# A change to a kernel

A Trainium2 kernel in raw Bass for eight cores. Each change is traced through the code before it is run; then its result is given, and at the end why.

## The inputs

From the reference program:

~~~python
kernel_name = 'mk_seq_preln_d1_jaxref_1024_4d04ab'
def setup_inputs(seed: int = 0):
    np.random.seed(seed)
    _w = jnp.asarray
    def _L0_attn_setup():
        import jax, jax.numpy as jnp
        import numpy as np
        B, S, D = (2, 2048, 1024)
        H = 16
        DH = D // H
        key = jax.random.key(seed)
        k1, k2, k3, k4 = jax.random.split(key, 4)
        scale = 0.02
        x = jax.random.normal(k1, (B, S, D), dtype=jnp.float32)
        W_query = jax.random.normal(k2, (D, D), dtype=jnp.float32) * scale
        W_key = jax.random.normal(k3, (D, D), dtype=jnp.float32) * scale
        W_value = jax.random.normal(k4, (D, D), dtype=jnp.float32) * scale
        return {'x': x, 'W_query': W_query, 'W_key': W_key, 'W_value': W_value}
    _L0_attn_in = _L0_attn_setup()
    def _L0_ffn_setup():
        import jax, jax.numpy as jnp
        import numpy as np
        B, S, D_MODEL, D_HIDDEN = (4, 2048, 1024, 4096)
        def act_quant(x):
            scale = 127.0 / jnp.clip(jnp.max(jnp.abs(x), axis=-1, keepdims=True), 1e-05)
            return jnp.clip(jnp.round(x * scale), -128, 127) / scale
        def weight_quant(w):
            scale = 1.0 / jnp.clip(jnp.mean(jnp.abs(w)), 1e-05)
            return jnp.clip(jnp.round(w * scale), -1, 1) / scale
        def bit_linear(x, w):
            xq = x + jax.lax.stop_gradient(act_quant(x) - x)
            wq = w + jax.lax.stop_gradient(weight_quant(w) - w)
            return jnp.einsum('bsd,hd->bsh', xq, wq)
        def depthwise_conv1d(x_bcl, w, b):
            y = jax.lax.conv_general_dilated(x_bcl, w, window_strides=(1,), padding=[(1, 1)], dimension_numbers=('NCH', 'OIH', 'NCH'), feature_group_count=x_bcl.shape[1])
            return y + b[None, :, None]
        key = jax.random.key(seed)
        ks = jax.random.split(key, 5)
        lim1 = 1.0 / np.sqrt(D_MODEL)
        lim2 = 1.0 / np.sqrt(D_HIDDEN)
        limc = 1.0 / np.sqrt(3.0)
        return {'x': jax.random.normal(ks[0], (B, S, D_MODEL), dtype=jnp.float32), 'w1': jax.random.uniform(ks[1], (D_HIDDEN, D_MODEL), jnp.float32, -lim1, lim1), 'conv_w': jax.random.uniform(ks[2], (D_HIDDEN, 1, 3), jnp.float32, -limc, limc), 'conv_b': jax.random.uniform(ks[3], (D_HIDDEN,), jnp.float32, -limc, limc), 'w2': jax.random.uniform(ks[4], (D_MODEL, D_HIDDEN), jnp.float32, -lim2, lim2)}
    _L0_ffn_in = _L0_ffn_setup()
    _d = {
        "L0_attn_x": _L0_attn_in["x"],
        "L0_attn_W_query": _L0_attn_in["W_query"],
        "L0_attn_W_key": _L0_attn_in["W_key"],
        "L0_attn_W_value": _L0_attn_in["W_value"],
        "L0_ffn_w1": _L0_ffn_in["w1"],
        "L0_ffn_conv_w": _L0_ffn_in["conv_w"],
        "L0_ffn_conv_b": _L0_ffn_in["conv_b"],
        "L0_ffn_w2": _L0_ffn_in["w2"],
    }
    _x0 = _d["L0_attn_x"]
    _d["L0_attn_x"] = jax.random.normal(jax.random.fold_in(jax.random.key(seed), 1), (8, 2048, 1024), dtype=_x0.dtype)
    del _x0
    return _d
~~~

## The kernel

This version passes the check below. Parts that the changes do not touch are left out, as marked.

~~~python
from contextlib import ExitStack
import numpy as np
import concourse.bass as bass
import concourse.mybir as mybir
from concourse.bass_utils import run_bass_kernel_spmd
F32 = mybir.dt.float32
BF16 = mybir.dt.bfloat16
F16 = mybir.dt.float16
F8 = mybir.dt.float8e4
I16 = mybir.dt.int16
AF = mybir.ActivationFunctionType
ALU = mybir.AluOpType
AX = mybir.AxisListType
S = 2048
D = 1024
H = 16
DH = 64
HID = 4096
NCORES = 8
NT = S // 128
GRP = 256
NGRP = S // GRP
VW = DH + 1
QD = 4 * GRP
HR = 12
NP = 8
RP = 8
PM = 3
def unit(t, kind, kc=None):
    at = {"full": ((0, kc, 512),), "a": ((0, 4 * t, 512),),
          "b": ((0, 4 * t + 1, 384), (384, 4 * t + 3, 128)),
          "c": ((256, 4 * t + 2, 256),)}[kind]
# ... lines 33 to 40 left out
UNITS = [(t, i) + u for t in range(4) for i, u in enumerate(units_of(t))]
UN = len(UNITS)
NU = NP * UN
FIRST = [n for n, (t, i, kind, at) in enumerate(UNITS) if i == 0]
LAST = FIRST[1:] + [UN]
def unit_of(u):
    hp, s = divmod(u, UN)
    return (hp,) + UNITS[s]
def masked_before(u):
    hp, s = divmod(u, UN)
    return 12 * hp + sum(kind != "full" for t, i, kind, at in UNITS[:s])
def value_slot(u):
    hp, t, i, kind, at = unit_of(u)
    return u - i + 5 + i // 2 if i < 4 else u + 3
def units_valued_in(slot):
    return [u for u in range(max(0, slot - 5), min(NU, slot - 2))
            if value_slot(u) == slot]
def build_program():
    nc = bass.Bass("TRN2", target_bir_lowering=False)
    x_h = nc.dram_tensor("x", [S, D], F32, kind="ExternalInput").ap()
    wqk_h = nc.dram_tensor("wqk", [NP, 2, 128, D], F32, kind="ExternalInput").ap()
    wv_h = nc.dram_tensor("wv", [D, D], F32, kind="ExternalInput").ap()
    w1q_h = nc.dram_tensor("w1q", [8, 128, HID], F32, kind="ExternalInput").ap()
    w2p_h = nc.dram_tensor("w2p", [128, 32 * D], F32, kind="ExternalInput").ap()
    convw_h = nc.dram_tensor("convw", [128, 96], F32, kind="ExternalInput").ap()
    convb_h = nc.dram_tensor("convb", [128, 32], F32, kind="ExternalInput").ap()
    idbf_h = nc.dram_tensor("idbf", [128, 128], BF16, kind="ExternalInput").ap()
    idf_h = nc.dram_tensor("idf", [128, 128], F32, kind="ExternalInput").ap()
    mask_h = nc.dram_tensor("mask", [128, 128], BF16, kind="ExternalInput").ap()
    negm_h = nc.dram_tensor("negm", [128, 128], BF16, kind="ExternalInput").ap()
    part32_h = nc.dram_tensor("part32", [128, 128], BF16, kind="ExternalInput").ap()
    onesf_h = nc.dram_tensor("onesf", [128, 128], F32, kind="ExternalInput").ap()
    out_h = nc.dram_tensor("out", [S, D], F32, kind="ExternalOutput").ap()
    x1scr = nc.dram_tensor("x1scr", [S, D], F32, kind="Internal").ap()
    t1scr = nc.dram_tensor("t1scr", [8, 128, HID], F8, kind="Internal").ap()
    t2scr = nc.dram_tensor("t2scr", [128, 32 * D], F8, kind="Internal").ap()
    es = ExitStack()
    with es:
        def sem(name):
            return es.enter_context(nc.semaphore(name))
        def sb(name, shape, dt, at=es):
            return at.enter_context(nc.sbuf_tensor(name, shape, dt))
        def ps(name, shape, dt, at=es):
            return at.enter_context(nc.psum_tensor(name, shape, dt))
# ... lines 85 to 110 left out
        v_q = sem("v_q")
        a_k = sem("a_k")
        g_sq = sem("g_sq")
        t_nrm = sem("t_nrm")
        v_nrm = sem("v_nrm")
        v_bias = sem("v_bias")
        t_sc = sem("t_sc")
        a_exp = sem("a_exp")
        g_mask = sem("g_mask")
        t_pv = sem("t_pv")
        v_epi = sem("v_epi")
        g_x1 = sem("g_x1")
        v_ws = sem("v_ws")
        v_fin = sem("v_fin")
        t_fin = sem("t_fin")
        g_guard = sem("g_guard")
        v_eps2 = sem("v_eps2")
# ... lines 128 to 151 left out
        a_own = sem("a_own")
# ... lines 153 to 158 left out
        smalls = sb("smalls", [128, 96], F32)
# ... lines 160 to 179 left out
        qn = sb("qn", [128, 8], F32, esA)
        kn = sb("kn", [128, 8], F32, esA)
        kmin = sb("kmin", [128, 8], F32, esA)
        nbias = sb("nbias", [128, 8], F32, esA)
# ... lines 184 to 194 left out
        PT = sb("PT", [128, RP * 1024], BF16, esA2)
# ... lines 196 to 223 left out
        psO = [ps(f"psO{i}", [128, 512], F32, esB) for i in range(2)]
        esB.close()
        block = es.enter_context(nc.Block())
        BEFORE = {7: 0, 9: 1, 12: 2, 13: 3, 14: 4, 15: 5}
        HALVES = []
        for hp in range(NP - 1):
            HALVES += [UN * hp + h for h in (0, 5, 9, 9, 14, 14, 14, 18, 18, 24,
                                             24, 27, 27, 32, 32, 32)]
        HALVES += [UN * 7 + h for h in (8, 8, 22, 22)]
        NSTEP = 64
        MAGIC = 12582912.0
        def wbuf_slot(n):
            return wbuf[:, (n % 2) * 2048:(n % 2 + 1) * 2048]
        def wbuf_landed(e, n):
            e.wait_ge(d_wb[n % 2], 16 * (n // 2 + 1))
        def wv_quarter(n):
            return wvst[:, 2 * n * D:2 * (n + 1) * D]
        def t8s_slot(i):
            return t8s[:, (i % 2) * 2048:(i % 2 + 1) * 2048]
        def x1_tile(st):
            return x1[:, D * st:D * (st + 1)]
        def q_chunk(c):
            return (qkE, qkO)[c // 4 % 2][:, 512 * (c % 4):512 * (c % 4 + 1)]
        def k_chunk(c):
            at = S + 512 * (c % 4)
            return (qkE, qkO)[c // 4 % 2][:, at:at + 512]
# ... lines 250 to 274 left out
        SCALED = {2: (0, 1), 3: (2,), 4: (3, 4), 5: (5,), 6: (6,), 7: (7,)}
        ROUNDED = {3: (0, 1), 4: (2,), 5: (3, 4), 6: (5,), 7: (6,)}
        TAKEN = (1, 3)
        MAXED = (1, 2)
        LASTQ = 8 * (NGRP - 1)
        def attention_over(e):
            e.wait_ge(t_pv, NU)
            e.wait_ge(a_exp, NU)
            e.wait_ge(v_ws, NSTEP)
            e.wait_ge(v_fin, 4)
            e.wait_ge(d_wo[0], 16 * 16)
            e.wait_ge(d_wo[1], 16 * 16)
# ... lines 287 to 290 left out
        def _(e):
            def load_x(st):
                e.dma_start(out=x1_tile(st), in_=x_h[128 * st:128 * (st + 1), :]
                            ).then_inc(d_x[st], 16)
# ... lines 295 to 299 left out
                ).then_inc(d_wv[n], 16)
            def load_w(k):
                if k >= 2:
                    e.wait_ge(v_ws, k - 1)
                i = k % 16
                if k // 16 in (1, 3):
                    src = w2p_h[:, 2048 * i:2048 * (i + 1)]
                else:
                    src = w1q_h[i // 2, :, 2048 * (i % 2):2048 * (i % 2 + 1)]
                e.dma_start(out=wbuf_slot(k), in_=src).then_inc(d_wb[k % 2], 16)
            e.dma_start(out=idbf[:], in_=idbf_h[:]).then_inc(d_id, 16)
            load_x(0)
# ... lines 312 to 323 left out
            for st in range(4, NT):
                load_x(st)
            def store_t(i):
                e.wait_ge(v_ws, 33 + i)
                if i < 16:
                    dst = t1scr[i // 2, :, 2048 * (i % 2):2048 * (i % 2 + 1)]
                else:
                    dst = t2scr[:, 2048 * (i - 16):2048 * (i - 15)]
                e.dma_start(out=dst, in_=t8s_slot(i)).then_inc(d_wo[i % 2], 16)
# ... lines 333 to 410 left out
        def _(e):
            def load_wqk(hp, w):
                if 2 * hp + w >= 1:
                    e.wait_ge(g_wqk, 2 * hp + w)
                e.dma_start(out=wqkst[:], in_=wqk_h[hp, w]).then_inc(d_wqk, 16)
            def cast_wqk(hp, w):
                if hp >= 2:
                    e.wait_ge(t_qk, 8 * (hp - 1))
                e.wait_ge(d_wqk, 16 * (2 * hp + w + 1))
                at = ((hp % 2) * 2 + w) * D
                e.tensor_copy(wqkb[:, at:at + 512], wqkst[:, 0:512])
                e.tensor_copy(wqkb[:, at + 512:at + 1024],
                              wqkst[:, 512:1024]).then_inc(g_wqk, 1)
            def square(c, w):
                if c >= 2:
                    e.wait_ge(t_nrm, 2 * (c - 2) + w + 1)
                at = 1024 * w + 512 * (c % 2)
                if w == 0:
                    e.wait_ge(v_q, c + 1)
                    src = q_chunk(c)
                else:
                    e.wait_ge(a_k, c + 1)
                    src = k_chunk(c)
                e.tensor_tensor(sqb[:, at:at + 512], src, src,
                                ALU.mult).then_inc(g_sq, 1)
            def mask_unit(u):
                hp, t, i, kind, at = unit_of(u)
                e.wait_ge(a_exp, u + 1)
                sl = pt_unit(u).rearrange("p (h w) -> p h w", w=512)
                for n, (x0, kc, width) in enumerate(at):
                    part = sl[:, :, x0:x0 + 128]
                    inst = e.tensor_tensor(
                        part, part,
                        maskt[:].unsqueeze(1).to_broadcast([128, 2, 128]),
                        ALU.mult)
                inst.then_inc(g_mask, 1)
# ... lines 447 to 457 left out
            def spill_x1(t):
                e.wait_ge(g_x1, 4 * (NP - 1) + t + 1)
                e.dma_start(
                    out=x1scr[512 * t:512 * (t + 1), :]
                    .rearrange("(m p) d -> p m d", p=128),
                    in_=x1[:, 4 * t * D:(4 * t + 4) * D].rearrange(
                        "p (m d) -> p m d", d=D)).then_inc(d_x1s[t], 16)
            def round_first(st):
                e.wait_ge(v_lnc, 1)
                e.wait_ge(g_x1, 4 * (NP - 1) + 1)
                e.wait_ge(t_sc, UN * (NP - 1))
                e.wait_ge(t_nrm, 8 * NP)
                if st >= 1:
                    e.wait_ge(g_xqs, st)
                e.tensor_scalar(xqf[:, (st % 2) * D:(st % 2 + 1) * D],
                                x1_tile(st), lcol(0, 8, 3)[:, st:st + 1],
                                lcol(0, 9, 3)[:, st:st + 1],
                                ALU.mult, ALU.add).then_inc(g_xqf, 1)
            def place_xqs(st):
                i = 0 if st < 3 else (st - 1) // 2
                j = st if st < 3 else (st - 1) % 2
                if st < 3:
                    e.wait_ge(g_xqf, st + 1)
                else:
                    e.wait_ge(a_xqf, st - 2)
                if st >= 2:
                    e.wait_ge(t_xqtr, st - 1)
                e.tensor_scalar(xqs[:, (st % 2) * D:(st % 2 + 1) * D],
                                xqf[:, (st % 2) * D:(st % 2 + 1) * D],
                                lcol(i, 10, 3)[:, j:j + 1],
                                lcol(i, 11, 3)[:, j:j + 1],
                                ALU.mult, ALU.add).then_inc(g_xqs, 1)
            def place_guards():
                e.wait_ge(t_qk, 8 * NP)
                ap = xqT[:].rearrange("p (c s) -> p c s", s=S + 2)
                e.memset(ap[:, :, 0:1], 0.0)
                e.memset(ap[:, :, S + 1:S + 2], 0.0).then_inc(g_guard, 1)
# ... lines 495 to 513 left out
            square(0, 1)
            cast_wqk(1, 0)
            load_wqk(1, 1)
            square(1, 0)
            square(1, 1)
            cast_wqk(1, 1)
            load_wqk(2, 0)
            for c in (2, 3):
                square(c, 0)
                square(c, 1)
            e.wait_ge(d_const, 80)
            for slot in range(NU + 8):
                hp, s = divmod(slot, UN)
                if 1 <= slot <= NU:
                    if unit_of(slot - 1)[3] != "full" and slot <= PM * UN:
                        mask_unit(slot - 1)
                if hp < NP - 1 and s % 9 == 5:
                    square(4 * (hp + 1) + s // 9, 0)
                if hp < NP - 1 and s % 9 == 8:
                    square(4 * (hp + 1) + s // 9, 1)
# ... lines 534 to 542 left out
                            spill_x1(3)
                if hp == NP - 1 and s == 6:
                    place_guards()
                if hp == NP - 1 and s in (21, 22, 24):
                    round_first((21, 22, 24).index(s))
                    place_xqs((21, 22, 24).index(s))
                if hp < NP - 2 and s == 10:
                    cast_wqk(hp + 2, 0)
                    load_wqk(hp + 2, 1)
# ... lines 552 to 588 left out
        def _(e):
# ... lines 590 to 598 left out
            def values(st):
                e.wait_ge(v_lnT, st + 1)
                e.wait_ge(a_wv, 4)
                e.wait_ge(g_wv, 4)
                for nh in range(2):
                    n = 2 * st + nh
                    if n >= 3:
                        m = n - 3
                        if m % 2 == 0:
                            e.wait_ge(v_v, m // 2 + 1)
                        else:
                            e.wait_ge(a_v, m // 2 + 1)
                    for kc in range(8):
                        inst = e.matmul(
                            psV[n % 3][:],
                            ln1T[:, S * kc + 128 * st:S * kc + 128 * (st + 1)],
                            Wvb[:, D * kc + 512 * nh:D * kc + 512 * (nh + 1)],
                            start=(kc == 0), stop=(kc == 7))
                    inst.then_inc(t_v, 1)
            def project(c, w, part, parts, bank):
# ... lines 619 to 636 left out
                if part == parts - 1:
                    inst.then_inc(t_qk, 1)
            def norms(c, w):
                e.wait_ge(g_sq, 2 * c + w + 1)
                if c <= 3 and 2 * c + w >= 1:
                    e.wait_ge(v_nrm, 2 * c + w)
                if c >= 4 and w == 0:
                    e.wait_ge(v_q, c + 1)
                if c >= 4 and w == 1:
                    e.wait_ge(a_k, c + 1)
                if (c, w) in ((15, 0), (23, 0)):
                    e.wait_ge(v_fin, 2 if c == 15 else 4)
                bank = psQK if c >= 4 and w == 0 else psN
                at = 1024 * w + 512 * (c % 2)
                e.matmul(bank[:], part32[:], sqb[:, at:at + 512], start=True,
                         stop=True).then_inc(t_nrm, 1)
            def weight_sum(f):
                e.wait_ge(v_q, 16 if f == 0 else 24)
                e.wait_ge(v_fin, 2 * f + 1)
                e.matmul(psQK[:, 0:1], onesf[:], smalls[:, 30:31],
                         start=True, stop=True).then_inc(t_fin, 1)
            def scores(u):
                hp, t, i, kind, at = unit_of(u)
                qk = (qkE, qkO)[hp % 2]
                if u >= 2:
                    e.wait_ge(a_exp, u - 1)
                bP = psS[u % 2]
                masked = hp >= PM and kind != "full"
# ... lines 665 to 703 left out
            def filler(s):
                if s == 0:
                    e.wait_ge(v_nrm, 8 * NP - 1)
                if s == 9:
                    e.wait_ge(v_nrm, 8 * NP)
                e.matmul((psQK, psN)[s >= 9][:], idbf[:], vaug[:, 0:512],
                         start=True, stop=True, skip_group_check=True)
            def transpose_xq(st):
                e.wait_ge(g_xqs, st + 1)
                if st >= 5:
                    e.wait_ge(a_srow, (st - 3) // 2)
                if st == 0:
                    e.wait_ge(v_nrm, 8 * NP)
                if 1 <= st <= 3:
                    e.wait_ge(v_xqT, st)
                if st >= 4:
                    e.wait_ge(a_xqT, st - 3)
                for c in range(8):
                    at = (st % 2) * D + 128 * c
                    inst = e.transpose(psTb[:, 128 * c:128 * (c + 1)],
                                       xqs[:, at:at + 128], idbf[:])
                inst.then_inc(t_xqtr, 1)
# ... lines 726 to 747 left out
            for slot in range(NU + 6):
# ... lines 749 to 751 left out
                if slot < NU:
                    if s in FIRST:
                        e.wait_ge(v_q, 4 * hp + FIRST.index(s) + 1)
                        e.wait_ge(a_k, 4 * hp + FIRST.index(s) + 1)
                    scores(slot)
                for u in units_valued_in(slot):
                    context(u)
                if slot == 1:
                    norms(3, 0)
                if k == 3 and 3 <= c - 1 < 4 * NP:
                    norms(c - 1, 1)
                if hp < NP - 1:
                    if k < 8:
                        project(c, k // 4, k % 4, 4, (psQK, psN)[k // 4])
                    if (hp, s) in ((2, 33), (4, 33)):
                        weight_sum(hp // 2 - 1)
                    if k == 8:
                        norms(c, 0)
                if hp == NP - 1:
                    filler(s)
                    if s in (25, 28, 31):
                        transpose_xq((s - 25) // 3)
            e.wait_ge(a_exp, NU)
            def first(q):
                e.wait_ge(d_w1[q % 3], 16 * (q // 3 + 1))
                if q % 8 == 0:
                    e.wait_ge(v_xqT, 3)
                    if q >= 8:
                        e.wait_ge(a_xqT, min(2 * (q // 8), NT - 3))
                for j in range(4):
                    n = 4 * q + j
# ... lines 783 to 841 left out
        def _(e):
# ... lines 843 to 866 left out
            def cast_wv(n):
                e.wait_ge(d_wv[n], 16)
                e.activation(out=Wvb[:, 2 * n * D:(2 * n + 1) * D],
                             in_=wvst[:, 2 * n * D:(2 * n + 1) * D],
                             func=AF.Identity).then_inc(a_wv, 1)
            def place_v(st):
                n = 2 * st + 1
                e.wait_ge(t_v, n + 1)
                at = (st * H + 8) * VW
                e.activation(
                    out=vaug[:, at:at + 8 * VW].rearrange(
                        "p (h w) -> p h w", w=VW)[:, :, 0:DH],
                    in_=psV[n % 3][:].rearrange("p (h w) -> p h w", w=DH),
                    func=AF.Identity).then_inc(a_v, 1)
            def rstd2(i):
                nonlocal own
                n = len(batch(i))
                e.wait_ge(v_eps2, i + 1)
                e.activation(out=lcol(i, 5, n), in_=lcol(i, 4, n),
                             func=AF.Ln).then_inc(a_own, 1)
                own += 1
                e.wait_ge(a_own, own)
                e.activation(out=lcol(i, 6, n), in_=lcol(i, 5, n), func=AF.Exp,
                             scale=-0.5).then_inc(a_rstd2, 1)
# ... lines 891 to 899 left out
            def place_xqT(st):
                e.wait_ge(t_xqtr, st + 1)
                e.activation(
                    out=xqT[:].rearrange("p (c s) -> p c s", s=S + 2)[
                        :, :, 1 + 128 * st:1 + 128 * (st + 1)],
                    in_=psTb[:].rearrange("p (c w) -> p c w", w=128),
                    func=AF.Identity).then_inc(a_xqT, 1)
            def place_k(c, bank):
                e.wait_ge(t_qk, 2 * c + 2)
                e.activation(out=k_chunk(c), in_=bank[:],
                             func=AF.Identity).then_inc(a_k, 1)
            def exponent(u):
                hp, t, i, kind, at = unit_of(u)
                it = 4 * hp + t
                if i == 0:
                    e.wait_ge(v_bias, it + 1)
                if u >= RP:
                    e.wait_ge(t_pv, u - RP + 1)
                e.wait_ge(t_sc, u + 1)
                e.activation(
                    out=pt_unit(u).rearrange("p (h w) -> p h w", w=512)[
                        :, :, at[0][0]:512],
                    in_=psS[u % 2][:].rearrange("p (h w) -> p h w", w=512)[
                        :, :, at[0][0]:512],
                    func=AF.Exp, scale=0.125,
                    bias=nbias[:, it % 8:it % 8 + 1]).then_inc(a_exp, 1)
# ... lines 926 to 936 left out
                    norm1(st + 3)
                if st % 4 == 3:
                    place_k(st // 4, psK)
            for slot in range(NU):
                hp, s = divmod(slot, UN)
                exponent(slot)
                if hp < NP - 1 and s % 9 == 7:
                    place_k(4 * (hp + 1) + s // 9, psN)
                if hp == NP - 1:
                    if s == 18:
                        rstd2(0)
                    if s == 32:
                        rstd2(1)
            attention_over(e)
            e.wait_ge(d_conv, 32)
# ... lines 952 to 997 left out
        def _(e):
            own = 0
            def done(inst):
                nonlocal own
                inst.then_inc(v_own, 1)
                own += 1
            def settled():
                e.wait_ge(v_own, own)
# ... lines 1006 to 1027 left out
            def place_v(st):
                n = 2 * st
                e.wait_ge(t_v, n + 1)
                at = st * H * VW
                e.tensor_copy(
                    vaug[:, at:at + 8 * VW].rearrange(
                        "p (h w) -> p h w", w=VW)[:, :, 0:DH],
                    psV[n % 3][:].rearrange("p (h w) -> p h w", w=DH)
                ).then_inc(v_v, 1)
            def place_q(c):
                e.wait_ge(t_qk, 2 * c + 1)
                e.tensor_copy(q_chunk(c), psQK[:]).then_inc(v_q, 1)
            def largest_norm(c, w):
                e.wait_ge(t_nrm, 2 * c + w + 1)
                bank = psQK if c >= 4 and w == 0 else psN
                to = (qn, kn)[w][:, c % 8:c % 8 + 1]
                e.tensor_reduce(to, bank[:], AX.X, ALU.max, negate=True
                                ).then_inc(v_nrm, 1)
            def place_bias(c):
                hp, t = divmod(c, 4)
                at = c % 8
                low = kn[:, at:at + 1]
                e.wait_ge(v_nrm, 2 * c + 2)
                if t >= 1:
                    low = kmin[:, at:at + 1]
                    before = (kn if t == 1 else kmin)[:, at - 1:at]
                    done(e.tensor_tensor(low, kn[:, at:at + 1], before, ALU.min))
                    settled()
                q = qn[:, at:at + 1]
                total, inv, prod, bound = (
                    smalls[:, 16 + n:17 + n] for n in range(4))
                e.tensor_scalar(prod, low, q, 4.0, ALU.mult, ALU.mult)
                done(e.tensor_scalar(total, low, q, -1e-20, ALU.add, ALU.min))
                settled()
                done(e.reciprocal(inv, total))
                settled()
                done(e.scalar_tensor_tensor(bound, prod, inv, total, ALU.mult,
                                            ALU.add))
                settled()
                if hp >= 2:
                    e.wait_ge(a_exp, UN * (hp - 2) + LAST[t])
                e.tensor_scalar_max(nbias[:, at:at + 1], bound, -80.0
                                    ).then_inc(v_bias, 1)
            def normalize_ctx(it):
                hp, t = divmod(it, 4)
                last = UN * hp + LAST[t] - 1
                pv = psPV[:].rearrange("p (h w) -> p h w", w=512)[
                    :, :, 0:4 * VW].rearrange("p h (m v) -> p h m v", v=VW)
                e.wait_ge(t_pv, last + 1)
                if it >= 1:
                    e.wait_ge(v_epi, it)
                done(e.reciprocal(recb[:].rearrange("p (h m) -> p h m", m=4),
                                  pv[:, :, :, DH]))
                settled()
                if it >= 2:
                    e.wait_ge(g_x1, it - 1)
                cx = ctx[:, 512 * (it % 2):512 * (it % 2 + 1)].rearrange(
                    "p (m h d) -> p h m d", h=2, d=DH)
                e.tensor_tensor(
                    cx, pv[:, :, :, 0:DH],
                    recb[:].rearrange("p (h m) -> p h m", m=4).unsqueeze(
                        3).to_broadcast([128, 2, 4, DH]),
                    ALU.mult).then_inc(v_epi, 1)
            def weight_half(k, n):
                wsl = wbuf_slot(k)[:, 1024 * n:1024 * (n + 1)]
                if n == 0:
                    wbuf_landed(e, k)
                if k < 32:
                    at = 32 + 2 * k + n
                    inst = e.tensor_reduce(smalls[:, at:at + 1], wsl, AX.X,
                                           ALU.add, apply_absolute_value=True)
                    if n == 1:
                        inst.then_inc(v_ws, 1)
                    return
                i = k - 32
                scol = 8 if i < 16 else 10
                part = slice(1024 * n, 1024 * (n + 1))
                if n == 0 and i >= 1:
                    e.wait_ge(v_ws, k)
                done(e.tensor_scalar(t1s[:, part], wsl, smalls[:, scol:scol + 1],
                                     -1.0, ALU.mult, ALU.max))
                settled()
                if n == 0 and i >= 2:
                    e.wait_ge(d_wo[i % 2], 16 * (i // 2))
                inst = e.tensor_scalar(t8s_slot(i)[:, part], t1s[:, part], 1.0,
                                       None, ALU.min, saturate=False)
                if n == 1:
                    inst.then_inc(v_ws, 1)
            def sum_columns(f):
                e.wait_ge(v_ws, 16 * (f + 1))
                if f == 1:
                    e.wait_ge(t_fin, 1)
                e.tensor_reduce(smalls[:, 30:31],
                                smalls[:, 32 + 32 * f:64 + 32 * f], AX.X,
                                ALU.add).then_inc(v_fin, 1)
            def mean_weight(f):
                scol = 8 + 2 * f
                e.wait_ge(t_fin, f + 1)
                done(e.tensor_scalar(smalls[:, scol + 1:scol + 2], psQK[:, 0:1],
                                     1.0 / float(D * HID), 1e-5, ALU.mult,
                                     ALU.max))
                settled()
                e.reciprocal(smalls[:, scol:scol + 1],
                             smalls[:, scol + 1:scol + 2]).then_inc(v_fin, 1)
            def place_xqT(st):
                e.wait_ge(t_xqtr, st + 1)
                e.tensor_copy(
                    xqT[:].rearrange("p (c s) -> p c s", s=S + 2)[
                        :, :, 1 + 128 * st:1 + 128 * (st + 1)],
                    psTb[:].rearrange("p (c w) -> p c w", w=128)
                ).then_inc(v_xqT, 1)
            def moments2(i, j):
                xs = tokens(e, batch(i)[j])
                e.bn_stats(bn6b[:, 12 * j:12 * j + 6], xs[:, 0:512])
                done(e.bn_stats(bn6b[:, 12 * j + 6:12 * j + 12], xs[:, 512:1024]))
                settled()
                mv = lnc[:, 48 * (i % 2) + 2 * j:48 * (i % 2) + 2 * j + 2]
                done(e.bn_aggr(mv, bn6b[:, 12 * j:12 * j + 12]))
            def largest(i, j):
                xs = tokens(e, batch(i)[j])
                done(e.tensor_reduce(pcol(i, 2, 3)[:, j:j + 1], xs, AX.X,
                                     ALU.max))
            def smallest(i, j):
                xs = tokens(e, batch(i)[j])
                done(e.tensor_reduce(pcol(i, 3, 3)[:, j:j + 1], xs, AX.X,
                                     ALU.max, negate=True))
# ... lines 1154 to 1161 left out
            def variance(i):
                n = len(batch(i))
                settled()
                e.tensor_scalar_add(lcol(i, 4, n), var_of(i, n),
                                    1e-5).then_inc(v_eps2, 1)
            def factors(i):
                n = len(batch(i))
                settled()
                e.tensor_tensor(pcol(i, 12, n), pcol(i, 2, n), mean_of(i, n),
                                ALU.subtract)
                done(e.tensor_tensor(lcol(i, 13, n), pcol(i, 3, n),
                                     mean_of(i, n), ALU.add))
                settled()
                done(e.tensor_tensor(pcol(i, 7, n), pcol(i, 12, n),
                                     lcol(i, 13, n), ALU.max))
                settled()
                e.wait_ge(a_rstd2, i + 1)
                done(e.tensor_tensor(pcol(i, 14, n), pcol(i, 7, n),
                                     lcol(i, 6, n), ALU.mult))
                settled()
                done(e.tensor_scalar_max(pcol(i, 14, n), pcol(i, 14, n), 1e-5))
                settled()
                e.reciprocal(pcol(i, 12, n), pcol(i, 14, n))
                done(e.tensor_scalar(pcol(i, 15, n), pcol(i, 14, n),
                                     1.0 / 127.0, smalls[:, 9:10], ALU.mult,
                                     ALU.mult))
                settled()
                e.tensor_copy(lcol(i, 10, n), pcol(i, 15, n))
                done(e.scalar_tensor_tensor(lcol(i, 8, n), pcol(i, 12, n), 127.0,
                                            lcol(i, 6, n), ALU.mult, ALU.mult))
                settled()
                e.tensor_scalar_mul(lcol(i, 11, n), pcol(i, 15, n), -1536.0)
                done(e.scalar_tensor_tensor(pcol(i, 13, n), mean_of(i, n), -1.0,
                                            lcol(i, 8, n), ALU.mult, ALU.mult))
                settled()
                e.tensor_scalar_add(lcol(i, 9, n), pcol(i, 13, n),
                                    1536.0).then_inc(v_lnc, 1)
# ... lines 1199 to 1205 left out
            for st in range(NT):
# ... lines 1207 to 1215 left out
                    largest_norm((st - 7) // 4, 0)
                if st in (8, 12):
                    largest_norm((st - 8) // 4, 1)
                    place_bias((st - 8) // 4)
                if st in BEFORE:
                    weight_half(BEFORE[st], 0)
                    weight_half(BEFORE[st], 1)
            for slot in range(NU + 8):
                hp, s = divmod(slot, UN)
                i, k = divmod(s, 9)
                c = 4 * (hp + 1) + i
                if slot == 0:
                    largest_norm(2, 1)
                    place_bias(2)
                if slot == 1:
                    largest_norm(3, 0)
                if s == 3 and hp >= 1:
                    normalize_ctx(4 * hp - 1)
                if k == 3 and 3 <= c - 1 < 4 * NP:
                    largest_norm(c - 1, 1)
                    place_bias(c - 1)
                if hp < NP - 1 and k == 4:
                    place_q(c)
                if s == 7 and hp < NP:
                    normalize_ctx(4 * hp)
                if s == 13:
                    normalize_ctx(4 * hp + 1)
                if s == 24:
                    normalize_ctx(4 * hp + 2)
                if (hp, s) in ((2, 31), (4, 31)):
                    sum_columns(hp // 2 - 1)
                if (hp, s) in ((2, 33), (4, 33)):
                    mean_weight(hp // 2 - 1)
                if hp < NP - 1 and k == 8:
                    largest_norm(c, 0)
                if hp == NP - 1:
                    if s in (9, 12, 15):
                        moments2(0, (s - 9) // 3)
                    if s in (10, 13, 16):
                        largest(0, (s - 10) // 3)
                    if s in (11, 14, 17):
                        smallest(0, (s - 11) // 3)
                    if s == 17:
                        variance(0)
                    if s == 20:
                        factors(0)
                    if s in (25, 28):
                        moments2(1, (s - 25) // 3)
                    if s in (26, 29):
                        largest(1, (s - 26) // 3)
                    if s in (27, 30):
                        smallest(1, (s - 27) // 3)
                    if s == 30:
                        variance(1)
                    if s == 34:
                        factors(1)
                    if s in (26, 29, 32):
                        place_xqT((s - 26) // 3)
                for h in range(HALVES.count(slot)):
                    n = HALVES.index(slot) + h
                    weight_half(6 + n // 2, n % 2)
            attention_over(e)
            e.wait_ge(d_conv, 32)
            def taps(q, js):
# ... lines 1280 to 1405 left out
_PROG_CACHE = {}
# ... lines 1407 to 1458 left out
~~~

## The check

Each version is built for the chip and then run in the instruction-level simulator with its race detector on. The run must end, and the outputs must be finite and agree with the reference within bounds. A version can fail by a data race, a semaphore race, a deadlock, NaN or inf, wrong values, a read of memory that it has not written, or a refusal by the build. The simulator fills memory that was never written with NaN and refuses most reads of bytes that still belong to an earlier tile.

## Change 1, to the kernel above

~~~diff
--- before.py
+++ after.py
@@ -51,6 +51,8 @@
     return 12 * hp + sum(kind != "full" for t, i, kind, at in UNITS[:s])
 def value_slot(u):
     hp, t, i, kind, at = unit_of(u)
+    if t == 1:
+        return u - i + 6 + i // 2
     return u - i + 5 + i // 2 if i < 4 else u + 3
 def units_valued_in(slot):
     return [u for u in range(max(0, slot - 5), min(NU, slot - 2))
@@ -113,7 +115,6 @@
         g_sq = sem("g_sq")
         t_nrm = sem("t_nrm")
         v_nrm = sem("v_nrm")
-        v_bias = sem("v_bias")
         t_sc = sem("t_sc")
         a_exp = sem("a_exp")
         g_mask = sem("g_mask")
@@ -121,6 +122,9 @@
         v_epi = sem("v_epi")
         g_x1 = sem("g_x1")
         v_ws = sem("v_ws")
+        a_ws = sem("a_ws")
+        g_own = sem("g_own")
+        g_bias = sem("g_bias")
         v_fin = sem("v_fin")
         t_fin = sem("t_fin")
         g_guard = sem("g_guard")
@@ -224,18 +228,25 @@
         psO = [ps(f"psO{i}", [128, 512], F32, esB) for i in range(2)]
         esB.close()
         block = es.enter_context(nc.Block())
-        BEFORE = {7: 0, 9: 1, 12: 2, 13: 3, 14: 4, 15: 5}
+        BEFORE = {7: 1, 9: 3, 12: 6, 13: 8, 14: 10, 15: 12}
+        ASIDE = {6: 0, 8: 2, 10: 4, 11: 5, 12: 7, 13: 9, 14: 11, 15: 13}
+        NASIDE = len(ASIDE)
         HALVES = []
         for hp in range(NP - 1):
-            HALVES += [UN * hp + h for h in (0, 5, 9, 9, 14, 14, 14, 18, 18, 24,
-                                             24, 27, 27, 32, 32, 32)]
-        HALVES += [UN * 7 + h for h in (8, 8, 22, 22)]
+            HALVES += [UN * hp + h for h in (0, 1, 5, 8, 9, 14, 17, 18, 19, 26,
+                                             27, 28, 32, 33)]
+        HALVES += [UN * 7 + h for h in (5, 8)]
         NSTEP = 64
         MAGIC = 12582912.0
         def wbuf_slot(n):
             return wbuf[:, (n % 2) * 2048:(n % 2 + 1) * 2048]
         def wbuf_landed(e, n):
             e.wait_ge(d_wb[n % 2], 16 * (n // 2 + 1))
+        def stepped(e, k):
+            if k in ASIDE.values():
+                e.wait_ge(a_ws, sum(n <= k for n in ASIDE.values()))
+            else:
+                e.wait_ge(v_ws, k + 1 - sum(n < k for n in ASIDE.values()))
         def wv_quarter(n):
             return wvst[:, 2 * n * D:2 * (n + 1) * D]
         def t8s_slot(i):
@@ -280,7 +291,7 @@
         def attention_over(e):
             e.wait_ge(t_pv, NU)
             e.wait_ge(a_exp, NU)
-            e.wait_ge(v_ws, NSTEP)
+            e.wait_ge(v_ws, NSTEP - NASIDE)
             e.wait_ge(v_fin, 4)
             e.wait_ge(d_wo[0], 16 * 16)
             e.wait_ge(d_wo[1], 16 * 16)
@@ -300,7 +311,7 @@
                 ).then_inc(d_wv[n], 16)
             def load_w(k):
                 if k >= 2:
-                    e.wait_ge(v_ws, k - 1)
+                    stepped(e, k - 2)
                 i = k % 16
                 if k // 16 in (1, 3):
                     src = w2p_h[:, 2048 * i:2048 * (i + 1)]
@@ -324,7 +335,7 @@
             for st in range(4, NT):
                 load_x(st)
             def store_t(i):
-                e.wait_ge(v_ws, 33 + i)
+                stepped(e, 32 + i)
                 if i < 16:
                     dst = t1scr[i // 2, :, 2048 * (i % 2):2048 * (i % 2 + 1)]
                 else:
@@ -433,6 +444,36 @@
                     src = k_chunk(c)
                 e.tensor_tensor(sqb[:, at:at + 512], src, src,
                                 ALU.mult).then_inc(g_sq, 1)
+            own = 0
+            def done(inst):
+                nonlocal own
+                inst.then_inc(g_own, 1)
+                own += 1
+            def settled():
+                e.wait_ge(g_own, own)
+            def place_bias(c):
+                hp, t = divmod(c, 4)
+                at = c % 8
+                low = kn[:, at:at + 1]
+                q = qn[:, at:at + 1]
+                total, prod, bound = (smalls[:, 16 + n:17 + n]
+                                      for n in range(3))
+                e.wait_ge(v_nrm, 2 * c + 2)
+                if t >= 1:
+                    low = kmin[:, at:at + 1]
+                    before = (kn if t == 1 else kmin)[:, at - 1:at]
+                    done(e.tensor_tensor(low, kn[:, at:at + 1], before, ALU.min))
+                    settled()
+                e.tensor_scalar(prod, low, q, 4.0, ALU.mult, ALU.mult)
+                done(e.tensor_scalar(total, low, q, -1e-20, ALU.add, ALU.min))
+                settled()
+                done(e.tensor_scalar(bound, prod, total, total, ALU.divide,
+                                     ALU.add))
+                settled()
+                if hp >= 2:
+                    e.wait_ge(a_exp, UN * (hp - 2) + LAST[t])
+                e.tensor_scalar_max(nbias[:, at:at + 1], bound, -80.0
+                                    ).then_inc(g_bias, 1)
             def mask_unit(u):
                 hp, t, i, kind, at = unit_of(u)
                 e.wait_ge(a_exp, u + 1)
@@ -514,6 +555,7 @@
             square(0, 1)
             cast_wqk(1, 0)
             load_wqk(1, 1)
+            place_bias(0)
             square(1, 0)
             square(1, 1)
             cast_wqk(1, 1)
@@ -521,12 +563,18 @@
             for c in (2, 3):
                 square(c, 0)
                 square(c, 1)
+                if c == 2:
+                    place_bias(1)
             e.wait_ge(d_const, 80)
             for slot in range(NU + 8):
                 hp, s = divmod(slot, UN)
                 if 1 <= slot <= NU:
                     if unit_of(slot - 1)[3] != "full" and slot <= PM * UN:
                         mask_unit(slot - 1)
+                if slot == 2:
+                    place_bias(2)
+                if s % 9 == 4 and 3 <= 4 * (hp + 1) + s // 9 - 1 < 4 * NP:
+                    place_bias(4 * (hp + 1) + s // 9 - 1)
                 if hp < NP - 1 and s % 9 == 5:
                     square(4 * (hp + 1) + s // 9, 0)
                 if hp < NP - 1 and s % 9 == 8:
@@ -543,9 +591,9 @@
                             spill_x1(3)
                 if hp == NP - 1 and s == 6:
                     place_guards()
-                if hp == NP - 1 and s in (21, 22, 24):
-                    round_first((21, 22, 24).index(s))
-                    place_xqs((21, 22, 24).index(s))
+                if hp == NP - 1 and s in (25, 26, 28):
+                    round_first((25, 26, 28).index(s))
+                    place_xqs((25, 26, 28).index(s))
                 if hp < NP - 2 and s == 10:
                     cast_wqk(hp + 2, 0)
                     load_wqk(hp + 2, 1)
@@ -644,14 +692,14 @@
                     e.wait_ge(v_q, c + 1)
                 if c >= 4 and w == 1:
                     e.wait_ge(a_k, c + 1)
-                if (c, w) in ((15, 0), (23, 0)):
-                    e.wait_ge(v_fin, 2 if c == 15 else 4)
+                if (c, w) in ((11, 0), (19, 0)):
+                    e.wait_ge(v_fin, 2 if c == 11 else 4)
                 bank = psQK if c >= 4 and w == 0 else psN
                 at = 1024 * w + 512 * (c % 2)
                 e.matmul(bank[:], part32[:], sqb[:, at:at + 512], start=True,
                          stop=True).then_inc(t_nrm, 1)
             def weight_sum(f):
-                e.wait_ge(v_q, 16 if f == 0 else 24)
+                e.wait_ge(v_q, 12 if f == 0 else 20)
                 e.wait_ge(v_fin, 2 * f + 1)
                 e.matmul(psQK[:, 0:1], onesf[:], smalls[:, 30:31],
                          start=True, stop=True).then_inc(t_fin, 1)
@@ -758,19 +806,19 @@
                     context(u)
                 if slot == 1:
                     norms(3, 0)
-                if k == 3 and 3 <= c - 1 < 4 * NP:
+                if k == 2 and 3 <= c - 1 < 4 * NP:
                     norms(c - 1, 1)
                 if hp < NP - 1:
                     if k < 8:
                         project(c, k // 4, k % 4, 4, (psQK, psN)[k // 4])
-                    if (hp, s) in ((2, 33), (4, 33)):
-                        weight_sum(hp // 2 - 1)
-                    if k == 8:
+                    if (hp, s) in ((1, 32), (3, 32)):
+                        weight_sum(hp // 2)
+                    if k == 7:
                         norms(c, 0)
                 if hp == NP - 1:
                     filler(s)
-                    if s in (25, 28, 31):
-                        transpose_xq((s - 25) // 3)
+                    if s in (29, 32, 35):
+                        transpose_xq((s - 29) // 3)
             e.wait_ge(a_exp, NU)
             def first(q):
                 e.wait_ge(d_w1[q % 3], 16 * (q // 3 + 1))
@@ -869,6 +917,14 @@
                 e.activation(out=Wvb[:, 2 * n * D:(2 * n + 1) * D],
                              in_=wvst[:, 2 * n * D:(2 * n + 1) * D],
                              func=AF.Identity).then_inc(a_wv, 1)
+            def weight_sums(k):
+                wbuf_landed(e, k)
+                for n in range(2):
+                    wsl = wbuf_slot(k)[:, 1024 * n:1024 * (n + 1)]
+                    at = 32 + 2 * k + n
+                    inst = e.activation(out=wsl, in_=wsl, func=AF.Abs,
+                                        accum_out=smalls[:, at:at + 1])
+                inst.then_inc(a_ws, 1)
             def place_v(st):
                 n = 2 * st + 1
                 e.wait_ge(t_v, n + 1)
@@ -912,7 +968,7 @@
                 hp, t, i, kind, at = unit_of(u)
                 it = 4 * hp + t
                 if i == 0:
-                    e.wait_ge(v_bias, it + 1)
+                    e.wait_ge(g_bias, it + 1)
                 if u >= RP:
                     e.wait_ge(t_pv, u - RP + 1)
                 e.wait_ge(t_sc, u + 1)
@@ -937,15 +993,17 @@
                     norm1(st + 3)
                 if st % 4 == 3:
                     place_k(st // 4, psK)
+                if st in ASIDE:
+                    weight_sums(ASIDE[st])
             for slot in range(NU):
                 hp, s = divmod(slot, UN)
                 exponent(slot)
                 if hp < NP - 1 and s % 9 == 7:
                     place_k(4 * (hp + 1) + s // 9, psN)
                 if hp == NP - 1:
-                    if s == 18:
+                    if s == 22:
                         rstd2(0)
-                    if s == 32:
+                    if s == 34:
                         rstd2(1)
             attention_over(e)
             e.wait_ge(d_conv, 32)
@@ -1043,31 +1101,6 @@
                 to = (qn, kn)[w][:, c % 8:c % 8 + 1]
                 e.tensor_reduce(to, bank[:], AX.X, ALU.max, negate=True
                                 ).then_inc(v_nrm, 1)
-            def place_bias(c):
-                hp, t = divmod(c, 4)
-                at = c % 8
-                low = kn[:, at:at + 1]
-                e.wait_ge(v_nrm, 2 * c + 2)
-                if t >= 1:
-                    low = kmin[:, at:at + 1]
-                    before = (kn if t == 1 else kmin)[:, at - 1:at]
-                    done(e.tensor_tensor(low, kn[:, at:at + 1], before, ALU.min))
-                    settled()
-                q = qn[:, at:at + 1]
-                total, inv, prod, bound = (
-                    smalls[:, 16 + n:17 + n] for n in range(4))
-                e.tensor_scalar(prod, low, q, 4.0, ALU.mult, ALU.mult)
-                done(e.tensor_scalar(total, low, q, -1e-20, ALU.add, ALU.min))
-                settled()
-                done(e.reciprocal(inv, total))
-                settled()
-                done(e.scalar_tensor_tensor(bound, prod, inv, total, ALU.mult,
-                                            ALU.add))
-                settled()
-                if hp >= 2:
-                    e.wait_ge(a_exp, UN * (hp - 2) + LAST[t])
-                e.tensor_scalar_max(nbias[:, at:at + 1], bound, -80.0
-                                    ).then_inc(v_bias, 1)
             def normalize_ctx(it):
                 hp, t = divmod(it, 4)
                 last = UN * hp + LAST[t] - 1
@@ -1103,7 +1136,7 @@
                 scol = 8 if i < 16 else 10
                 part = slice(1024 * n, 1024 * (n + 1))
                 if n == 0 and i >= 1:
-                    e.wait_ge(v_ws, k)
+                    stepped(e, k - 1)
                 done(e.tensor_scalar(t1s[:, part], wsl, smalls[:, scol:scol + 1],
                                      -1.0, ALU.mult, ALU.max))
                 settled()
@@ -1114,7 +1147,8 @@
                 if n == 1:
                     inst.then_inc(v_ws, 1)
             def sum_columns(f):
-                e.wait_ge(v_ws, 16 * (f + 1))
+                stepped(e, 16 * f + 15)
+                e.wait_ge(a_ws, NASIDE)
                 if f == 1:
                     e.wait_ge(t_fin, 1)
                 e.tensor_reduce(smalls[:, 30:31],
@@ -1216,7 +1250,6 @@
                     largest_norm((st - 7) // 4, 0)
                 if st in (8, 12):
                     largest_norm((st - 8) // 4, 1)
-                    place_bias((st - 8) // 4)
                 if st in BEFORE:
                     weight_half(BEFORE[st], 0)
                     weight_half(BEFORE[st], 1)
@@ -1226,51 +1259,50 @@
                 c = 4 * (hp + 1) + i
                 if slot == 0:
                     largest_norm(2, 1)
-                    place_bias(2)
                 if slot == 1:
                     largest_norm(3, 0)
                 if s == 3 and hp >= 1:
                     normalize_ctx(4 * hp - 1)
-                if k == 3 and 3 <= c - 1 < 4 * NP:
-                    largest_norm(c - 1, 1)
-                    place_bias(c - 1)
-                if hp < NP - 1 and k == 4:
-                    place_q(c)
                 if s == 7 and hp < NP:
                     normalize_ctx(4 * hp)
                 if s == 13:
                     normalize_ctx(4 * hp + 1)
                 if s == 24:
                     normalize_ctx(4 * hp + 2)
-                if (hp, s) in ((2, 31), (4, 31)):
-                    sum_columns(hp // 2 - 1)
-                if (hp, s) in ((2, 33), (4, 33)):
-                    mean_weight(hp // 2 - 1)
-                if hp < NP - 1 and k == 8:
+                if k == 2 and 3 <= c - 1 < 4 * NP:
+                    largest_norm(c - 1, 1)
+                if hp < NP - 1 and k == 4:
+                    place_q(c)
+                if (hp, s) in ((1, 31), (3, 31)):
+                    sum_columns(hp // 2)
+                if (hp, s) in ((1, 33), (3, 33)):
+                    mean_weight(hp // 2)
+                if hp < NP - 1 and k == 7:
                     largest_norm(c, 0)
                 if hp == NP - 1:
-                    if s in (9, 12, 15):
-                        moments2(0, (s - 9) // 3)
-                    if s in (10, 13, 16):
-                        largest(0, (s - 10) // 3)
-                    if s in (11, 14, 17):
-                        smallest(0, (s - 11) // 3)
-                    if s == 17:
+                    if s in (9, 14, 18):
+                        moments2(0, (9, 14, 18).index(s))
+                    if s in (10, 15, 19):
+                        largest(0, (10, 15, 19).index(s))
+                    if s in (11, 17, 21):
+                        smallest(0, (11, 17, 21).index(s))
+                    if s == 21:
                         variance(0)
-                    if s == 20:
+                    if s == 25:
                         factors(0)
-                    if s in (25, 28):
-                        moments2(1, (s - 25) // 3)
-                    if s in (26, 29):
-                        largest(1, (s - 26) // 3)
-                    if s in (27, 30):
-                        smallest(1, (s - 27) // 3)
-                    if s == 30:
+                    if s in (26, 31):
+                        moments2(1, (26, 31).index(s))
+                    if s in (27, 32):
+                        largest(1, (27, 32).index(s))
+                    if s in (28, 33):
+                        smallest(1, (28, 33).index(s))
+                    if s == 33:
                         variance(1)
-                    if s == 34:
-                        factors(1)
-                    if s in (26, 29, 32):
-                        place_xqT((s - 26) // 3)
+                    if s in (30, 33):
+                        place_xqT((s - 30) // 3)
+                if slot == NU:
+                    place_xqT(2)
+                    factors(1)
                 for h in range(HALVES.count(slot)):
                     n = HALVES.index(slot) + h
                     weight_half(6 + n // 2, n % 2)
~~~

### Trace

1. The diff, in order:
- `value_slot`: a new branch for `t == 1`, one slot later for early units; `units_valued_in` is unchanged.
- Semaphores: `v_bias` removed; `a_ws`, `g_own`, `g_bias` added.
- `BEFORE` renumbered (VectorE, 6 steps); `ASIDE` added (ScalarE, 8 steps); `HALVES` now has 14 entries per `hp` for 7 values, plus 2.
- `stepped(e, k)` added; `attention_over`, `load_w` and `store_t` use it or the reduced count.
- `place_bias` moves from VectorE to GpSimd: `kmin`, `nbias`, `smalls[:, 16:19]`, with a divide in place of the reciprocal.
- `round_first`/`place_xqs`, `norms`, `weight_sum`, `filler` neighbours and `transpose_xq` change slots.
- ScalarE `weight_sums`: reads `wbuf`, writes it in place, accumulates into `smalls[:, 32+2k+n]`.
- `rstd2`, `largest_norm`, moments, `place_xqT`, `sum_columns`, `mean_weight` change slots; the last `weight_half(6 + n // 2, n % 2)` is a context line.

2. Geometry. `LAST` ends at `UN`, the chunk loop steps by 9, and `masked_before` counts 12 masked units per `hp`. With 4t full units and a, b, c per t, the sizes are 3, 7, 11, 15, so UN = 36, NU = 288, `FIRST` = 0, 3, 10, 21. `units_of` is left out, but the slots and `masked_before` agree with this.

3. `value_slot` for t = 1, hp 0: u = 3..9, i = 0..6, u - i = 3. The slots are 9, 9, 10, 10, 11, 11, 12. `units_valued_in(slot)` tests u from slot-5 to slot-3. Slot 9 tests u = 4, 5, 6, so u = 3 (distance 6) is not tested. Slot 10 tests 5, 6, 7 and yields 5, 6. Slot 11 tests 6, 7, 8 and yields 7, 8. Slot 12 yields 9. Is unit 3 valued at any other slot? Its value slot is 9 only, so `context(3)` is never issued. The same holds for units 39, 75, ... up to 255: eight units in all. Before the change, u = 3 gave slot 8, whose range 3..5 held it.

4. What follows from the lost units. `context` is left out, so its increment is not visible; the consumers count one per unit: `e.wait_ge(t_pv, u - RP + 1)`, `e.wait_ge(t_pv, last + 1)`, `e.wait_ge(t_pv, NU)`. If each context adds one, `t_pv` ends at 280 and `attention_over` waits for 288 for ever. It can stick far earlier: `normalize_ctx(1)` waits for `t_pv` 10, which needs the context of unit 10, and that may itself wait for `v_epi`. A stall is thus a strong finding, at about slot 13 of the first head pair or later.

5. The weight steps. `ASIDE` values are 0, 2, 4, 5, 7, 9, 11, 13; `BEFORE` values are 1, 3, 6, 8, 10, 12. Together they are k = 0..13, once each. `HALVES` has 7·14 + 2 = 100 entries, so 50 steps, which would fit k = 14..63. The call is still `weight_half(6 + n // 2, n % 2)`, so the steps run as k = 6..55. The count still agrees: 6 + 50 = 56 = NSTEP - 8, so the total wait closes while the indices do not.

6. Does the repeated step 6 read safe bytes? At VectorE slot 0, n = 0 gives `weight_half(6, 0)`; slot 1 gives `weight_half(6, 1)`. It reads `wbuf_slot(6)`, that is buffer half 0. Its only landing wait is `wbuf_landed(e, 6)`: `d_wb[0]` at 16·4 = 64, met already by loads 0, 2, 4, 6.

7. Who else writes half 0 then? `load_w(14)` waits `stepped(12)`: 12 is not aside, and seven aside values lie below it (0, 2, 4, 5, 7, 9, 11), so `v_ws` at 13 - 7 = 6. The six `BEFORE` steps give exactly 6 at st = 15, before slot 0. `load_w(14)` may therefore be issued from then on, and it writes half 0 while VectorE reads it under the name of step 6. Even if the load has landed already, the wait for 64 does not show it: completion of load 14 is 16·8 = 128. The Trainium skill's page on DMA says only the full increment of that DMA means its data has landed. Nothing printed orders read and write in either direction: load 14's own gate is met before the read is reached. The calls of `load_w` are partly left out; only a further wait ahead of load 14, itself made after slot 1, would order them.

8. One trip more. `weight_half(6, 1)` raises `v_ws` to 7. `load_w(16)` waits `stepped(14)` = 15 - 8 = 7, so a false step releases it. Then `weight_half(7)` reads half 1 with `d_wb[1]` at 64, while `load_w(15)`, gated by `stepped(13)` = `a_ws` 8, writes it. This repeats the same conflict. Each later step reads a buffer whose load is eight numbers ahead. The last step is k = 55; steps 56..63 never run, so t2 would also be incomplete.

9. `weight_half` also writes `smalls[:, 44:46]` again for k = 6; column values would be overwritten by sums of other data, spoiling the mean. `smalls` columns of k = 7 were written by ScalarE through `accum_out`; `sum_columns` waits on both. This is a value fault behind the race.

10. `weight_sums` itself: reads after `wbuf_landed`, overwrites `wsl` in place, and the second half carries `a_ws`. `load_w(k+2)` waits `stepped(k)`, for k = 0: `a_ws` 1; k = 5: `a_ws` 4; k = 13: `a_ws` 8. ScalarE's queue is strict FIFO, per the Trainium skill's PSUM page, so eight ordered increments match. For VectorE steps, k = 1 gives 2 - 1 = 1, k = 6 gives 7 - 4 = 3, k = 12 gives 6; these match the six.

11. `place_bias` on GpSimd: all operands are SBUF, so the PSUM ban is not touched. `e.wait_ge(v_nrm, 2 * c + 2)` covers `qn` and `kn` for chunk c; `kmin` is now written and read on GpSimd with `settled()` between. `prod` is followed by `total` with `g_own` on the latter; each core works on its own partitions, so no cross-core read arises. `exponent` waits `g_bias` it + 1. Whether the builder takes `ALU.divide` with pointer scalars there, the Trainium skill does not say.

12. Order at k = 7/8: `norms(c, 0)` at k = 7 waits `v_q` c + 1 from `place_q` at k = 4, and `largest_norm(c, 0)` follows at k = 7. `weight_sum` at s = 32 waits `v_q` 12 for hp 1: chunks to 4·2 + 3 = 11, where 11's `place_q` is at s = 31. VectorE does `place_q` then `sum_columns` at 31, then `mean_weight` at 33, and `norms(11, 0)` waits `v_fin` 2 at s = 34. This closes.

13. Weighing. The unordered read of `wbuf` half 0 against load 14 begins at VectorE slots 0 and 1 and needs no unlucky timing to be unordered. The missing `context(3)` stalls the run only from slot 13 or later. A race detector that is on during the run should therefore meet the buffer conflict first. The stall ranks second, and a refusal of the GpSimd divide, or of an accumulation group left without its first unit, is a small remainder. The forecast is a data race on `wbuf`.

Verdict before the run: it fails with a data race (chance of passing: 2 in 100).

### Result

The version was refused by the build.

~~~text
AssertionError: tensor_scalar on nc.gpsimd: op0=divide and op1=add must each be one of bypass, add, subtract, mult, max, min, is_equal, is_gt, is_ge, is_le, is_lt, the Pool engine's TENSOR_SCALAR op set (neuron-cc: NCC_IXCG966 "Instruction engine check failed (Pool)"; a bit-vector op pair is a Vector-engine-only form there, NCC_IBIR766). not_equal and the bit-vector ops run on nc.vector.tensor_scalar; divide, pow, mod and abs_max on neither engine's tensor_scalar
  line 1441, in _get_program: _PROG_CACHE[0] = build_program()
  line 421, in build_program: @block.gpsimd
  line 558, in _: place_bias(0)
  line 470, in place_bias: done(e.tensor_scalar(bound, prod, total, total, ALU.divide,
~~~

## Trying a fix

The build refuses place_bias(0), called in the Pool block: tensor_scalar there has op0=divide, op1=add, and divide is in neither engine's tensor_scalar set. The change introduced it while replacing reciprocal on the move; step 11 left it open. With a and b the negated low and q, the bias was -(a+b) - 4ab/(a+b). Since 4ab/(a+b) is at most a+b, twice total is an equally safe bound, lower by (a-b)²/(a+b). The bias likely cancels against the ones column of vaug. Add, mult and max suffice, so the work stays on GpSimd; a g_bias wait guards the reused total. Steps 3 and 5 hold: t=1, i=0 has slot distance 6, outside slot-5, and HALVES follows fourteen steps, so it must begin at 14.

~~~diff
--- before.py
+++ after.py
@@ -56,5 +56,5 @@
     return u - i + 5 + i // 2 if i < 4 else u + 3
 def units_valued_in(slot):
-    return [u for u in range(max(0, slot - 5), min(NU, slot - 2))
+    return [u for u in range(max(0, slot - 6), min(NU, slot - 2))
             if value_slot(u) == slot]
 def build_program():
@@ -457,6 +457,5 @@
                 low = kn[:, at:at + 1]
                 q = qn[:, at:at + 1]
-                total, prod, bound = (smalls[:, 16 + n:17 + n]
-                                      for n in range(3))
+                total = smalls[:, 16:17]
                 e.wait_ge(v_nrm, 2 * c + 2)
                 if t >= 1:
@@ -465,13 +464,11 @@
                     done(e.tensor_tensor(low, kn[:, at:at + 1], before, ALU.min))
                     settled()
-                e.tensor_scalar(prod, low, q, 4.0, ALU.mult, ALU.mult)
-                done(e.tensor_scalar(total, low, q, -1e-20, ALU.add, ALU.min))
-                settled()
-                done(e.tensor_scalar(bound, prod, total, total, ALU.divide,
-                                     ALU.add))
+                if c >= 1:
+                    e.wait_ge(g_bias, c)
+                done(e.tensor_scalar(total, low, q, 2.0, ALU.add, ALU.mult))
                 settled()
                 if hp >= 2:
                     e.wait_ge(a_exp, UN * (hp - 2) + LAST[t])
-                e.tensor_scalar_max(nbias[:, at:at + 1], bound, -80.0
+                e.tensor_scalar_max(nbias[:, at:at + 1], total, -80.0
                                     ).then_inc(g_bias, 1)
             def mask_unit(u):
@@ -1306,5 +1303,5 @@
                 for h in range(HALVES.count(slot)):
                     n = HALVES.index(slot) + h
-                    weight_half(6 + n // 2, n % 2)
+                    weight_half(14 + n // 2, n % 2)
             attention_over(e)
             e.wait_ge(d_conv, 32)
~~~

GpSimd now uses only add, mult and max for the bias. Every unit is valued once, and the 100 halves cover steps 14 to 63, so v_ws reaches 56 with the matching buffer loads. The looser bound could underflow only if query and key norms differed greatly; the inputs make them alike. Left-out PSUM and load ordering, disturbed by the moved slots, is the chief remaining risk. Chance of passing: 77 in 100.

The patched version was refused by the build.

~~~text
AssertionError: tensor_tensor on nc.gpsimd: min with in0 dt.float32, in1 dt.float32 and out dt.float32 has no Pool-engine datapath: with a floating-point out the Pool engine runs only pow, or add, subtract and mult on floating-point inputs (neuron-cc: NCC_IBIR766 "the Pool engine only supports pow/add/subtract/mult for float TensorTensor", or NCC_IXCG966 / NCC_IXCG083 when in0 is a 32- or 64-bit integer); use nc.vector.tensor_tensor
  line 1438, in _get_program: _PROG_CACHE[0] = build_program()
  line 421, in build_program: @block.gpsimd
  line 564, in _: place_bias(1)
  line 464, in place_bias: done(e.tensor_tensor(low, kn[:, at:at + 1], before, ALU.min))
~~~

### A second try, on top of the first

The first fault is gone: place_bias(0) now builds, its tensor_scalar and tensor_scalar_max included. One that it hid shows at place_bias(1). There t is 1, so the branch t >= 1, skipped for chunk 0, issues tensor_tensor on GpSimd with ALU.min over float32 kn columns. The message allows only pow, add, subtract and mult for float tensor_tensor there. The change moved this line unaltered from VectorE. The running minimum can instead be a tensor_scalar, whose Pool set, by the first message, has min: the earlier column is [128, 1], so it serves as pointer scalar. A second min against 0.0 is harmless, as negated maxima of summed squares are never above zero. g_own and settled() stay. The other printed float tensor_tensor on GpSimd use mult.

~~~diff
--- before.py
+++ after.py
@@ -462,5 +462,6 @@
                     low = kmin[:, at:at + 1]
                     before = (kn if t == 1 else kmin)[:, at - 1:at]
-                    done(e.tensor_tensor(low, kn[:, at:at + 1], before, ALU.min))
+                    done(e.tensor_scalar(low, kn[:, at:at + 1], before, 0.0,
+                                         ALU.min, ALU.min))
                     settled()
                 if c >= 1:
~~~

The new instruction has the form already accepted in place_bias(0), float32 columns with a pointer scalar and an immediate, and both its operators are in the listed set. Values and ordering are those of the intended minimum. No later GpSimd bias instruction is new to the build. What remains is the run itself: the moved slots, the renumbered steps and left-out PSUM waits have not yet been simulated. Chance of passing: 77 in 100.

The patched version passed the check.

The pass confirms that the build takes the new `tensor_scalar` forms and that slots, steps and values check out together; the patched version was not run on a chip. It cures the fault and keeps the bias on GpSimd, giving up the tighter bound. No run tested the `g_bias` wait, `slot - 6` or `14 + n // 2` alone. That the bias cancels rests on lines left out; the run shows only that the outputs stay within bounds with the looser one. The first try's "GpSimd now uses only add, mult and max for the bias" is false: `ALU.min` remained.

## Why change 1 failed

Two rules decide the case, both stated by the build's messages. A Pool `tensor_scalar` takes only ops of its listed set, which has `min` but no `divide`. A `tensor_tensor` there with a floating-point output has another set, `pow`, `add`, `subtract` and `mult`, without `min`. An op's legality therefore depends on the instruction form as well as on the engine.

Before the change both computations ran on VectorE, in forms that the build accepted. It divided by `e.reciprocal(inv, total)` followed by `scalar_tensor_tensor` with `ALU.mult` and `ALU.add`, and it took the running minimum with its own `tensor_tensor`. The move carried the second line over unaltered.

The builder runs the `@block.gpsimd` body in order. Chunk 0 has `t` equal to 0 and skips the minimum, so the quotient was refused first and hid the other. No semaphore or buffer question was simulated until both were mended.

On a chip. The build refuses this version, so no program exists and nothing reaches a chip.

The trace in hindsight. Step 11 went wrong. It reached the line, left open whether the builder takes `ALU.divide` there, and turned to semaphores; step 13 made that "a small remainder", and the verdict named a data race where the build refused. An open legality question has to be settled before faults met only in a run are ranked, because the build comes first. The code gave a hint: VectorE's own version divided through `e.reciprocal`, and no `tensor_scalar` printed in the kernel before the change used `divide`. Step 11 also passed over the float `tensor_tensor` with `ALU.min`, for which it checked only the memory space and the waits. The sets themselves come only from the messages.

The other findings are separate, and no run tested them alone. Step 3's arithmetic holds: unit 3 gets slot 9, whose range starts at 4. Step 5 also recounts correctly: the calls run steps 6 to 55. Both are mended in the patched version, with `slot - 6` and `14 + n // 2`; the race and the stall remain likely, untested forecasts.

To carry over. When arithmetic moves to the Pool engine, settle for each instruction form, `tensor_scalar` and `tensor_tensor` apart, that it accepts each op and dtype there before weighing run-time faults, since a refusal by the build comes before any race or stall.
